# A change to a kernel

A Trainium2 kernel in raw Bass. Each change is traced through the code before it is run; then its result is given, and at the end why.

## The inputs

From the reference program:

~~~python
kernel_name = 'mk_gnn_ffn_d2_gnn_r32_637e79'
~~~

The reference program's inputs, by name, type and shape:

~~~text
x: float32 [3125, 256]
src: int32 [53125]
dst: int32 [53125]
L0_gnn_W: float32 [256, 256]
L0_gnn_att_src: float32 [4, 64]
L0_gnn_att_dst: float32 [4, 64]
L0_gnn_bias: float32 [256]
L0_ffn_W_gat: float32 [256, 16]
L0_ffn_att_src: float32 [4, 4]
L0_ffn_att_dst: float32 [4, 4]
L0_ffn_b_gat: float32 [16]
L0_ffn_ln_gamma: float32 [16]
L0_ffn_ln_beta: float32 [16]
L0_ffn_W1: float32 [4, 256, 512]
L0_ffn_b1: float32 [4, 512]
L0_ffn_W2: float32 [4, 512, 256]
L0_ffn_b2: float32 [4, 256]
L0_ffn_edge_index: int32 [2, 32768]
L1_gnn_W_in: float32 [256, 256]
L1_gnn_b_in: float32 [256]
L1_gnn_W_agg: float32 [3, 256, 256]
L1_gnn_W_self: float32 [3, 256, 256]
L1_gnn_b_hid: float32 [3, 256]
L1_gnn_W_out: float32 [256, 256]
L1_gnn_b_out: float32 [256]
L1_ffn_router_w: float32 [8, 256]
L1_ffn_w1: float32 [8, 256, 256]
L1_ffn_b1: float32 [8, 256]
L1_ffn_w2: float32 [8, 256, 256]
L1_ffn_b2: float32 [8, 256]
~~~

## The kernel

This version passes the check below. Parts that the changes do not touch are left out, as marked.

~~~python
import numpy as np
import concourse.bass as bass
from concourse import mybir
from contextlib import ExitStack, contextmanager
FP32 = mybir.dt.float32
F32R = mybir.dt.float32r
I32 = mybir.dt.int32
ALU = mybir.AluOpType
ACT = mybir.ActivationFunctionType
AX = mybir.AxisListType.X
RMAX = bass.bass_isa.ReduceOp.max
N, D = 3125, 256
P, T = 125, 25
G, J = 5, 5
HEADS = 4
E1 = 53125
C1 = 416
Q = 4
B1 = C1 // Q
C1P = C1 + 2 * Q
E2 = 32768
C2 = E2 // 128
B2 = C2 // Q
C2P = C2 + 2 * Q
PAD = N
CW = 450
NG = 7
CC = CW * NG
CELLS = (N + 1) * CC
ROWS = N + 1
KQ = 5
MSG = 260
TAB = 264
TRASH_MARK = 1024.0
NOW = 2
LATER = (Q - NOW) * B1
BESIDE = 3
BEFORE = LATER - BESIDE * B2
EXACT = 4096
HALF = CC // 2
MERGES = 2 * T
class Chain:
    def __init__(self, eng, sem):
        self.eng, self.sem, self.base, self.k = eng, sem, 0, 0
    def __call__(self, ins):
        ins.then_inc(self.sem, 1)
        self.k += 1
        self.eng.wait_ge(self.sem, self.base + self.k)
    @contextmanager
    def loop(self, turns, per):
        base, k = self.base, self.k
        with self.eng.Fori(0, turns) as i:
            self.base, self.k = base + (i * per + k), 0
            yield i
            assert self.k == per, (self.k, per)
        self.base, self.k = base, k + turns * per
def build_model(nc, x, src, dst, gat_W, gat_as, gat_ad, gat_b, rt_W, rt_as, rt_ad, rt_b, rt_gamma, rt_beta,
                f0_W1, f0_b1, f0_W2, f0_b2, rt_edges, gn_Win, gn_bin, gn_Wagg, gn_Wself, gn_bhid, gn_Wout,
                gn_bout, f1_router, f1_W1, f1_b1, f1_W2, f1_b2, out):
    ctx = ExitStack()
    with ctx:
        def sb(name, shape, dt=FP32):
            return ctx.enter_context(nc.sbuf_tensor(name, shape, dt))
        def shared(name, shape, later):
            def aligned(n):
                return -(-n // 32) * 32
            sizes = [aligned(4 * int(np.prod(sh[1:]))) for _, sh, _ in later]
            size = max(aligned(4 * int(np.prod(shape[1:]))), sum(sizes))
            with nc.sbuf_tensor(name, [shape[0], size // 4], FP32) as first:
                pass
            views = [sb(n, sh, dt) for n, sh, dt in later]
            if size > sum(sizes):
                sb(name + "_rest", [shape[0], (size - sum(sizes)) // 4])
            return [first] + views
        def sem(name):
            return ctx.enter_context(nc.semaphore(name))
        counts = [nc.dram_tensor(f"counts{k}", [CELLS + 128, 1], FP32).ap() for k in range(2)]
        sums = [nc.dram_tensor(f"sums{k}", [ROWS + 128, MSG], FP32).ap() for k in range(2)]
        tab_src = nc.dram_tensor("tab_src", [ROWS, TAB], FP32).ap()
        rt_src = nc.dram_tensor("rt_src", [N, 24], FP32).ap()
        X = sb("X", [P, T, D])
        BIG1, Z_hi = shared("BIG1", [128, T * TAB], [("Z_hi", [P, T, D], F32R)])
        BIG2, *piece = shared("BIG2", [128, KQ * KQ * CW], [(f"piece{k}", [P, KQ, CW], F32R) for k in range(KQ)])
        XT = sb("XT", [128, 2, CC])
        FW, Z_lo, Wagg = shared("FW", [128, 8192], [("Z_lo", [P, T, D], F32R), ("Wagg", [128, 3, 2, D], FP32)])
        RD = sb("RD", [128, CC])
# ... lines 87 to 100 left out
        bin_T = sb("bin_T", [128, 2])
        bhid_T = sb("bhid_T", [128, 3, 2])
        ident = sb("ident", [128, 128])
        ones = sb("ones", [128, 128])
        lower = sb("lower", [128, 128])
        dupw = sb("dupw", [128, 128])
        tie = sb("tie", [128, 8, 8])
        iota_i = sb("iota_i", [128, P], I32)
        iota_f = sb("iota_f", [128, P])
        pidx_i = sb("pidx_i", [128, 3], I32)
        pidx_f = sb("pidx_f", [128, 3])
        lane = pidx_f[:, 2:3]
        flag = sb("flag", [128, 8], I32)
        stats = sb("stats", [P, T, 6])
        ln = sb("ln", [P, 8, T])
        small = sb("small", [P, 10, T, HEADS])
        amax = sb("amax", [P, 2, HEADS])
        s16 = sb("s16", [P, 3, T, 16])
        tab2 = sb("tab2", [P, T, 24])
# ... lines 120 to 124 left out
        def column(k, dt=FP32):
            first = k * C1P if k < 7 else CC + (k - 7) * C1P
            part = xt_flat[:, first:first + C1P]
            return part if dt == FP32 else part.bitcast(dt)
        e_src, e_dst = column(0, I32), column(1, I32)
        src_f, dst_f, key_f, off_row, off_cell, dst_p, dst_t, div_f = (column(k) for k in range(2, 10))
# ... lines 131 to 134 left out
        hrow = BIG1[0:P, 0:T * D].rearrange("p (t h c) -> p t h c", h=HEADS, c=64)
        def carve(big, at, shape):
            size = int(np.prod(shape))
            names = "abcd"[:len(shape)]
            view = big[:, at:at + size].rearrange(
                f"p ({' '.join(names)}) -> p {' '.join(names)}", **dict(zip(names, shape)))
            return view, at + size
        at = 0
        gath, at = carve(BIG2, at, [2, Q, TAB])
        same, at = carve(BIG2, at, [2, Q, 128])
        msg, at = carve(BIG2, at, [2, Q, MSG])
        msum, at = carve(BIG2, at, [2, Q, MSG])
        samek, at = carve(BIG2, at, [Q, 128])
        diag, at = carve(BIG2, at, [3, Q, 128])
        owner, at = carve(BIG2, at, [Q, 128])
        picked, at = carve(BIG2, at, [Q, T, 8])
        onet, at = carve(BIG2, at, [2, Q, T])
        scr = picked.rearrange("p q t c -> p (q t c)")[:, 0:Q * 128].rearrange("p (q n) -> p q n", q=Q)
        assert at <= KQ * KQ * CW
        slot_i = sb("slot_i", [128, 2, 3, Q], I32)
        slot_f = sb("slot_f", [128, 2, 6, Q])
        late_i = sb("late_i", [128, 2, BESIDE], I32)
        late_f = sb("late_f", [128, 2, BESIDE])
        wgt = sb("wgt", [128, 2, Q, HEADS])
        uve = sb("uve", [128, Q, 8])
        sums_sb = BIG2[0:P, 0:T * MSG].rearrange("p (t h c) -> p t h c", h=HEADS, c=65)
        sums1_sb = FW[0:P, 0:T * MSG]
        kept, _ = carve(FW, T * MSG, [2, 2 * (B1 + 1)])
        at = 0
        gath2, at = carve(BIG1, at, [2, Q, 24])
        onep, at = carve(BIG1, at, [2, Q, P])
        msg2, at = carve(BIG1, at, [Q, 20])
        spread, at = carve(BIG1, at, [2, Q, T, 20])
        pd, at = carve(BIG1, at, [C2P])
        td, at = carve(BIG1, at, [C2P])
        dd, at = carve(BIG1, at, [C2P])
        halves, at = carve(BIG1, at, [C2P])
# ... lines 172 to 175 left out
        hh, at = carve(BIG2, 0, [2, 4, J * P])
# ... lines 177 to 180 left out
        bank = [ctx.enter_context(nc.psum_tensor(f"bank{k}", [128, 512], FP32)) for k in range(8)]
# ... lines 182 to 194 left out
        consts2 = sem("consts2")
# ... lines 196 to 201 left out
        S = [{k: sem(f"{k}_{i}") for k in ("xn", "tr", "xT", "h", "hev")} for i in range(4)]
# ... lines 203 to 205 left out
        f_out = sem("f_out")
        tab_rdy = sem("tab_rdy")
        tab_st = sem("tab_st")
        gidx = sem("gidx")
        gat_s = [sem(f"gathered{s}") for s in range(2)]
        diag_rdy = sem("diag_rdy")
        bc_rdy = sem("bc_rdy")
        prep = sem("prep")
        compared = sem("compared")
        msg_rdy = sem("msg_rdy")
        agg_rdy = sem("agg_rdy")
        msum_rdy = sem("msum_rdy")
        row_sc = [sem(f"row_sc{k}") for k in range(2)]
        cell_sc = [sem(f"cell_sc{k}") for k in range(2)]
        own_rdy = sem("own_rdy")
        pick_mm = sem("pick_mm")
        pick_done = sem("pick_done")
        diag2_rdy = sem("diag2_rdy")
        bc2_rdy = sem("bc2_rdy")
        own2_rdy = sem("own2_rdy")
        pick2_mm = sem("pick2_mm")
        pick2_done = sem("pick2_done")
        mg_ld = [sem(f"mg_ld{k}") for k in range(2)]
        mg_st = [sem(f"mg_st{k}") for k in range(2)]
        mg_sum = sem("mg_sum")
# ... lines 231 to 246 left out
        EX = [{k: sem(f"{k}_e{i}") for k in ("up", "act", "dn", "acc")} for i in range(2)]
# ... lines 248 to 270 left out
        COUNTED = [16 * (1 + NOW * B1 + LATER // 2), 16 * (1 + LATER // 2)]
        LD_GN = 16 * (3 + 3)
# ... lines 273 to 275 left out
        def free(n, j):
            return n + (2 if j == 0 else 1)
        @block.sync
        def _(sp):
# ... lines 280 to 290 left out
            for k in range(2):
                sv = sums[k][0:N, :].rearrange("(p t) c -> p (t c)", t=T)
                for a in range(0, T * MSG, CC):
                    b = min(a + CC, T * MSG)
                    sp.dma_start(sv[:, a:b], zrow[0:P, 0:b - a]).then_inc(z_sums, 16)
                sp.dma_start(sums[k][N:N + 129, :].rearrange("(a b) c -> a (b c)", b=3), zrow[0:43, 0:3 * MSG]).then_inc(z_sums, 16)
            sp.dma_start(tab_src[N:N + 1, :], zrow[0:1, 0:TAB]).then_inc(z_sums, 16)
            def clear_rest(k):
                sp.dma_start(counts[k][N * CC:N * CC + CC + 128, 0].rearrange("(o n) -> o n", n=149), zrow[0:22, 0:149]).then_inc(z_counts[k], 16)
# ... lines 300 to 319 left out
            halves_of = counts[1][0:N * CC, 0].rearrange("(p m n) -> p m n", m=2 * T, n=HALF)
            with sp.Fori(0, 2 * T) as i:
                sp.wait_ge(prep, i * 2 + 1)
                sp.dma_start(halves_of[:, bass.ds(i, 1), :].rearrange("p o n -> p (o n)"), zrow[0:P, 0:HALF]).then_inc(z_counts[1], 16)
            clear_rest(1)
            for k in range(2):
                sp.wait_ge(row_sc[k], 16 * (2 * B1 + k))
            for s in range(2):
                sp.wait_ge(gat_s[s], 64 * (B1 // 2 + 1))
            sp.wait_ge(prep, B1 + 1)
            sp.wait_ge(pick_mm, B1 + 1)
            for k, to in enumerate((BIG2[0:P, 0:T * MSG], sums1_sb)):
                sp.dma_start(to.rearrange("p (t c) -> p t c", c=MSG), sums[k][0:N, :].rearrange("(p t) c -> p t c", t=T)).then_inc(ld_sums, 16)
            sp.wait_ge(rt_tab_rdy, 1)
            sp.dma_start(rt_src.rearrange("(p t) c -> p t c", t=T), tab2[:, :, :]).then_inc(rt_tab_st, 16)
            cells = counts[0][0:N * CC, 0].rearrange("(p k n) -> p k n", k=T, n=CC)
            def stream(q, g):
                for k in range(KQ):
                    if k < KQ - 1:
                        sp.wait_ge(pc_free, q * (KQ - 1) + (k + 1))
                    else:
                        sp.wait_ge(ag_mm, q + 1)
                    sp.dma_start(piece[k][:, :, :].bitcast(FP32), cells[:, KQ * k:KQ * k + KQ, bass.ds(g * CW, CW)]).then_inc(pc_ld[k], 16)
            sp.wait_ge(rt_agg, 2)
            for k in range(2):
# ... lines 345 to 356 left out
            with sp.Fori(0, G) as g:
                def fetch(i):
                    sp.wait_ge(mg_st[i % 2], g * (8 * per) + 16 * (i // 2 + 1))
                    sp.sem_inc(sp_steps, 1)
                    sp.wait_ge(mg_row, g * per + (i + 1))
                    for a, c in ((merge_a, 0), (merge_b, 1)):
                        sp.dma_start(a[i % 2], parts[c][:, bass.ds(g * per + i, 1), :].rearrange("p o n -> p (o n)")).then_inc(mg_ld[i % 2], 16)
                def put(i):
                    sp.wait_ge(mg_sum, g * per + (i + 1))
                    sp.dma_start(parts[0][:, bass.ds(g * per + i, 1), :].rearrange("p o n -> p (o n)"), merge_a[i % 2]).then_inc(mg_st[i % 2], 16)
                fetch(0)
                for i in range(1, per):
# ... lines 369 to 383 left out
            with sp.Fori(0, 3) as l:
                sp.wait_ge(gn_mm, l * NG + 1)
                sp.dma_start(Wself[:, :, :], gn_Wself[bass.ds(l, 1), :, :].rearrange("o (k p) n -> p (o k) n", p=128)).then_inc(ld_wself, 16)
                with sp.Fori(0, NG) as g:
                    stream(l * NG + g, g)
# ... lines 389 to 399 left out
        def _(pool):
# ... lines 401 to 414 left out
            pool.affine_select(out=tie[:, :, :], in_=tie[:, :, :], compare_op=ALU.is_gt, fill=0.0, base=0,
                               pattern=[[1, 8], [-1, 8]], channel_multiplier=0).then_inc(consts, 1)
            pool.iota(iota_i[:, :], pattern=[[1, P]], base=0, channel_multiplier=0).then_inc(consts, 1)
            pool.iota(pidx_i[:, 0:1], pattern=[[0, 1]], base=ROWS, channel_multiplier=1).then_inc(consts, 1)
            pool.iota(pidx_i[:, 1:2], pattern=[[0, 1]], base=CELLS, channel_multiplier=1).then_inc(consts, 1)
            pool.iota(pidx_i[:, 2:3], pattern=[[0, 1]], base=0, channel_multiplier=1).then_inc(consts, 1)
            pool.wait_ge(mx, 1)
            pool.partition_all_reduce(amax[:, 1, :], amax[:, 0, :], P, RMAX).then_inc(mxr, 1)
            def gather(s, j, table, buf, done):
                pool.indirect_dma_start(
                    out=buf[:, s, j, :], out_offset=None, in_=table,
                    in_offset=bass.IndirectOffsetOnAxis(ap=slot_i[:, s, 0, j:j + 1], axis=0)).then_inc(done[s], 16)
            first = (tab_src, gath, gat_s)
            pool.wait_ge(tab_st, 16)
# ... lines 429 to 433 left out
            pool.wait_ge(z_counts[0], 16 * (T + 1))
            def ahead(k, rows, cells):
                if rows:
                    pool.dma_start(sums[k][ROWS:ROWS + 1, :], zrow[0:1, 0:MSG]).then_inc(row_sc[k], 16)
                if cells:
                    pool.dma_start(counts[k][CELLS:CELLS + 128, 0].rearrange("(o n) -> o n", o=1), zrow[0:1, 0:128]).then_inc(cell_sc[k], 16)
            def count(k, cell, number):
                pool.indirect_dma_start(
                    out=counts[k], out_offset=bass.IndirectOffsetOnAxis(ap=cell, axis=0),
                    in_=number, in_offset=None, compute_op=ALU.add).then_inc(cell_sc[k], 16)
            pool.sem_inc(sc_done, 1)
            ahead(0, False, True)
            ahead(1, True, False)
            with pool.Fori(0, B1 // 2) as it:
                for s in range(2):
                    b = it * 2 + s
                    pool.wait_ge(gidx, b + 3)
                    pool.wait_ge(prep, b + 1)
                    pool.wait_ge(msum_rdy, b + 3)
                    pool.wait_ge(cell_sc[0], b * 32 + 16)
                    pool.sem_inc(pool_steps, 1)
                    for j in range(Q):
                        pool.indirect_dma_start(
                            out=sums[j % 2], out_offset=bass.IndirectOffsetOnAxis(ap=slot_i[:, s, 1, j:j + 1], axis=0),
                            in_=msum[:, s, j, :], in_offset=None, compute_op=ALU.add).then_inc(row_sc[j % 2], 16)
                        if j % 2 == 0:
                            count(0, slot_i[:, s, 2, j // 2:j // 2 + 1], slot_f[:, s, 0, j // 2:j // 2 + 1])
                        gather(s, j, *first)
                        pool.wait_ge(row_sc[(j + 1) % 2], b * 32 + 16 * (j // 2 + 1))
                        if j == 1:
                            pool.wait_ge(cell_sc[0], b * 32 + 32)
                        pool.sem_inc(pool_steps, 1)
                        if j == 0:
                            pool.sem_inc(sc_done, 1)
            for s in range(2):
                pool.wait_ge(gat_s[s], 64 * (B1 // 2 + 1))
            pool.wait_ge(z_counts[1], 16 * (2 * T + 1))
            ahead(1, False, True)
            pool.wait_ge(prep, B1 + 1)
            late_base = [16 * (1 + NOW * B1), 16]
            def fetch_late(s, m, n, turn):
                pool.tensor_copy(late_i[:, s, 0:n], kept[:, 0, bass.ds(m, n)])
                pool.tensor_copy(late_f[:, s, 0:n], kept[:, 1, bass.ds(m, n)]).then_inc(late_idx, 1)
                pool.wait_ge(late_idx, turn + 1)
                pool.sem_inc(pool_steps, 1)
            def count_late(s, i, k, earlier):
                pool.wait_ge(cell_sc[k], earlier * 16 + late_base[k])
                pool.sem_inc(pool_steps, 1)
                count(k, late_i[:, s, i:i + 1], late_f[:, s, i:i + 1])
# ... lines 483 to 516 left out
        def _(pe):
            mm = pe.matmul
            pe.wait_ge(consts, 13)
            def tiles(i, product=None, done=None):
                s = S[i]
                pe.sem_inc(s["tr"], 5)
                if product:
                    pe.sem_inc(s["h"], 2)
                with pe.Fori(0, G) as g:
                    def turn(j):
                        n = g * J + j
                        pe.wait_ge(s["xn"], n + 1)
                        pe.wait_ge(s["xT"], free(n, j))
                        for k in range(2):
                            last = pe.transpose(bank[j % 2][:, k * P:(k + 1) * P], xn_s[:, j, k * 128:(k + 1) * 128], ident[0:P, 0:P])
                        last.then_inc(s["tr"], 1)
                    def multiply(j):
                        n = g * J + j
                        pe.wait_ge(s["xT"], n + 3)
                        pe.wait_ge(s["hev"], free(n, j))
                        product(j).then_inc(s["h"], 1)
                    for j in range(J):
                        turn(j)
                        if product and j:
                            multiply(j - 1)
                    if product:
                        multiply(J - 1)
            def with_weights(w, width):
                def product(j):
                    for k in range(2):
                        last = mm(bank[2 + j % 2][0:P, 0:width], xT_s[:, j % 2, k, :], w[:, k, :], start=k == 0, stop=k == 1)
                    return last
                return product
            pe.wait_ge(ld_gat, 64)
            tiles(0, with_weights(Wg, D))
            def spread_numbers(banks):
                for k, bk in banks:
                    last = mm(bank[bk][:, :], ones[:, :], diag[:, k, :, :].rearrange("p q n -> p (q n)"), start=True, stop=True)
                return last
            def pick(b0):
                for j in range(Q):
                    last = mm(bank[b0 + j // 2][:, (j % 2) * T * 8:(j % 2 + 1) * T * 8], owner[0:P, j, :],
                              uv[:, :, :].rearrange("p t c -> p (t c)"), start=True, stop=True)
                return last
            rows = ((0, 0), (1, 1), (2, 6))
            pe.wait_ge(diag_rdy, 1)
            spread_numbers(rows).then_inc(bc_rdy, 1)
            pe.wait_ge(own_rdy, 1)
            pe.wait_ge(compared, 1)
            pick(6).then_inc(pick_mm, 1)
            with pe.Fori(0, B1 // 2) as it:
                for s in range(2):
                    b = it * 2 + s
                    pe.wait_ge(diag_rdy, b + 2)
                    pe.wait_ge(compared, b + 1)
                    pe.wait_ge(pick_done, b + 1)
                    spread_numbers(rows).then_inc(bc_rdy, 1)
                    pe.wait_ge(msg_rdy, b + 1)
                    pe.wait_ge(msum_rdy, b + 2)
                    for j in range(Q):
                        last = mm(bank[2 + j][:, 0:MSG], same[:, s, j, :], msg[:, s, j, :], start=True, stop=True)
                    last.then_inc(agg_rdy, 1)
                    pe.wait_ge(own_rdy, b + 2)
                    pick(6).then_inc(pick_mm, 1)
            pe.wait_ge(ld_rt, 128)
            tiles(1, with_weights(W16, 16))
            for_router = bank[0]
            zero_l, zero_r = RD[:, 0:P], RD[:, 0:T * 20]
            pe.sem_inc(spread_used, 2)
            pe.wait_ge(rt_tab_rdy, 1)
            mm(for_router[0:P, 0:T * 20], zero_l, zero_r, start=True, stop=False, skip_group_check=True).then_inc(rt_agg, 1)
            rows2 = ((0, 1),)
            pe.wait_ge(diag2_rdy, 1)
            spread_numbers(rows2).then_inc(bc2_rdy, 1)
            pe.wait_ge(own2_rdy, 1)
            pick(2).then_inc(pick2_mm, 1)
            pe.wait_ge(diag2_rdy, 2)
            spread_numbers(rows2).then_inc(bc2_rdy, 1)
            with pe.Fori(0, B2 // 2) as it:
                for s in range(2):
                    b = it * 2 + s
                    pe.wait_ge(diag2_rdy, b + 3)
                    pe.wait_ge(own2_rdy, b + 2)
                    spread_numbers(rows2).then_inc(bc2_rdy, 1)
                    pe.wait_ge(pick2_done, b + 1)
                    pick(2).then_inc(pick2_mm, 1)
                    pe.wait_ge(spread_rdy, b + 1)
                    for j in range(Q):
# ... lines 605 to 611 left out
                    def up(e):
                        for m in range(n_m):
                            c = e * n_m + m
                            a = 2 * (c % 2)
                            pe.wait_ge(s["act"], g * (n_e * n_m) + (c + 1))
                            for lo, width, bk in ((0, 3 * P, a), (3 * P, 2 * P, a + 1)):
                                for k in range(2):
                                    last = mm(bank[bk][:, 0:width], w1[:, e, k, m * 128:(m + 1) * 128],
                                              XT[:, k, bass.ds(g * (J * P) + lo, width)], start=k == 0, stop=k == 1)
                            last.then_inc(s["up"], 1)
                    def down(e):
                        pe.wait_ge(s["act"], g * (n_e * n_m) + ((e + 1) * n_m + 2))
                        for j in range(J):
                            c = e * J + j
                            pe.wait_ge(s["acc"], g * (n_e * J) + (c + 1))
                            for m in range(n_m):
                                last = mm(bank[4 + c % 2][0:P, 0:D], hh[:, e % 2, m, j * P:(j + 1) * P], w2[:, e, m, :],
                                          start=m == 0, stop=m == n_m - 1)
                            last.then_inc(s["dn"], 1)
# ... lines 631 to 642 left out
            with pe.Fori(0, NG) as g:
                pe.wait_ge(deg_ev, g + 1)
                mm(bank[7][:, 0:CW], ones[0:P, :], RD[0:P, bass.ds(g * CW, CW)], start=True, stop=True).then_inc(deg_mm, 1)
            pe.wait_ge(ld_gn, LD_GN)
            pe.wait_ge(ld_win, 16)
# ... lines 648 to 656 left out
            def tile_cols(k, t):
                return XT[:, k, 0:N].rearrange("p (a t) -> p t a", t=T)[:, t, :]
            pe.wait_ge(rd_done, 1)
            largest = pe.value_load(flag[0:1, 0:1])
            with pe.Fori(0, 3) as l:
# ... lines 662 to 670 left out
                with pe.Fori(0, NG) as g:
                    q = l * NG + g
                    def aggregate(dt):
                        for k in range(KQ):
                            pe.wait_ge(pc_ld[k], q * 16 + 16)
                            for r in range(KQ):
                                t = KQ * k + r
                                for f in range(2):
                                    for z in (Z_hi, Z_lo):
                                        last = mm(bank[4 + f][:, 0:CW], z[:, t, f * 128:(f + 1) * 128].bitcast(dt), piece[k][:, r, :].bitcast(dt),
                                                  start=t == 0 and z is Z_hi, stop=t == T - 1 and z is Z_lo)
                            last.then_inc(pc_free if k < KQ - 1 else ag_mm, 1)
                    pe.wait_ge(ag_read, q + 1)
                    pe.sem_inc(pe_steps, 1)
# ... lines 685 to 706 left out
        def _(act):
            step = Chain(act, act_chain)
            fn = act.activation
            def root(i):
                act.wait_ge(ln_var, i + 1)
                fn(ln[:, 3, :], ln[:, 2, :], ACT.Sqrt).then_inc(ln_std, 1)
            def tiles(i, wide=None, store=None):
                s = S[i]
                act.sem_inc(s["xT"], 2)
                if store:
                    act.sem_inc(s["hev"], 2)
                with act.Fori(0, G) as g:
                    def copy(j):
                        n = g * J + j
                        act.wait_ge(s["tr"], n + 6)
                        if store:
                            act.wait_ge(s["h"], free(n, j))
                        got = bank[j % 2][:, 0:2 * P].rearrange("p (k n) -> p k n", k=2)
                        if wide:
                            last = fn(wide(n), got, ACT.Copy)
                        if store:
                            last = fn(xT_s[:, j % 2, :, :], got, ACT.Copy)
                        last.then_inc(s["xT"], 1)
                    def take(j):
                        n = g * J + j
                        act.wait_ge(s["h"], n + 3)
                        store(j, n).then_inc(s["hev"], 1)
                    for j in range(J):
                        copy(j)
                        if store and j:
                            take(j - 1)
                    if store:
                        take(J - 1)
            root(0)
            tiles(0, store=lambda j, n: fn(tab_h[:, n, :, 0:64], bank[2 + j % 2][0:P, 0:D].rearrange("p (h c) -> p h c", h=HEADS), ACT.Copy))
            def factors():
                for k, scale in ((4, 0.8), (5, 0.2), (6, 0.8), (7, -0.8)):
                    source = small[:, 2 if k < 6 else 3 if k == 6 else 8, :, :]
                    last = fn(small[:, k, :, :], source, ACT.Exp, scale=scale)
                last.then_inc(f_out, 1)
            act.wait_ge(f_in, 1)
            factors()
            act.sem_inc(msum_rdy, 2)
            def diagonals(b, numbers, ready):
                for k, a in enumerate(numbers):
                    for j in range(Q):
                        last = fn(diag[:, k, j, :], ident[:, :], ACT.Copy, scale=a[:, bass.ds(b * Q + j, 1)] if not isinstance(b, int) else a[:, b * Q + j:b * Q + j + 1])
                last.then_inc(ready, 1)
            act.wait_ge(idx_dve, 1)
            act.wait_ge(consts, 13)
            numbers1 = (dst_f, key_f, dst_p)
            diagonals(0, numbers1, diag_rdy)
            with act.Fori(0, B1 // 2) as it:
                for s in range(2):
                    b = it * 2 + s
                    act.wait_ge(bc_rdy, b + 1)
                    diagonals(b + 1, numbers1, diag_rdy)
                    act.wait_ge(agg_rdy, b + 1)
                    act.wait_ge(sc_done, b + 1)
                    for j in range(Q):
                        last = fn(msum[:, s, j, :], bank[2 + j][:, 0:MSG], ACT.Copy)
                    last.then_inc(msum_rdy, 1)
            root(1)
            tmajor = XT[:, :, 0:N].rearrange("p k (t n) -> p k t n", n=P)
            tiles(1, wide=lambda n: tmajor[:, :, n, :],
                  store=lambda j, n: fn(s16[:, 0, n, :], bank[2 + j % 2][0:P, 0:16], ACT.Copy))
            act.wait_ge(f_in, 2)
            factors()
            act.wait_ge(rt_tab_rdy, 1)
            diagonals(0, (pd,), diag2_rdy)
            act.wait_ge(bc2_rdy, 1)
            diagonals(1, (pd,), diag2_rdy)
# ... lines 779 to 782 left out
            act.wait_ge(ln_var, 3)
            fn(ln[:, 3, :], ln[:, 2, :], ACT.Sqrt).then_inc(ln_std, 1)
            act.wait_ge(f_in, 3)
            fn(small[:, 1, :, :], small[:, 1, :, :], ACT.Exp).then_inc(f_out, 1)
            def experts(i, n_e, n_m):
                s = EX[i]
# ... lines 789 to 816 left out
            with act.Fori(0, 3) as l:
                for t in range(T):
                    act.wait_ge(z_mm, l * T + (t + 1))
                    fn(Z_hi[:, t, :], bank[t % 2][0:P, 0:D], ACT.Copy).then_inc(z_hi, 1)
                with act.Fori(0, NG) as g:
                    act.wait_ge(gn_sum, l * NG + g + 2)
# ... lines 823 to 828 left out
            act.wait_ge(f_in, 4)
            fn(gates[:, :, :], gates[:, :, :], ACT.Exp).then_inc(f_out, 1)
            act.wait_ge(ld_f1, LD_F1)
            experts(1, 8, 2)
        @block.vector
        def _(dve):
            step = Chain(dve, dve_chain)
            tt, ts, stt = dve.tensor_tensor, dve.tensor_scalar, dve.scalar_tensor_tensor
            def cast(shape, a, axis):
                return a.unsqueeze(axis).to_broadcast(shape)
            dve.wait_ge(consts, 13)
            dve.tensor_copy(iota_f[:, :], iota_i[:, :])
            step(dve.tensor_copy(pidx_f[:, :], pidx_i[:, :]))
            ts(dupw[:, :], lower[:, :], TRASH_MARK, 1.0, ALU.mult, ALU.add).then_inc(consts2, 1)
            dve.wait_ge(ld_edges, 64)
            dve.tensor_copy(src_f, e_src)
            step(dve.tensor_copy(dst_f, e_dst))
            step(stt(key_f, dst_f, float(CC), src_f, ALU.mult, ALU.add))
            ts(off_row, dst_f, -1.0, pidx_f[:, 0:1], ALU.mult, ALU.add)
            step(ts(off_cell, key_f, -1.0, pidx_f[:, 1:2], ALU.mult, ALU.add))
            def divide(n, p, t, tmp, whole):
                step(ts(tmp, n, 0.5, 1.0 / T, ALU.add, ALU.mult))
                step(ts(tmp, tmp, -0.5, None, ALU.add))
                step(dve.tensor_copy(whole, tmp))
                step(dve.tensor_copy(p, whole))
                step(stt(t, p, -float(T), n, ALU.mult, ALU.add))
                step(ts(tmp, t, float(T), None, ALU.is_ge))
                step(tt(p, p, tmp, ALU.add))
                step(stt(t, tmp, -float(T), t, ALU.mult, ALU.add))
# ... lines 858 to 874 left out
            def rsqrt(i):
                dve.wait_ge(ln_std, i + 1)
                step(dve.reciprocal(ln[:, 4, :], ln[:, 3, :]))
                step(tt(ln[:, 4, :], ln[:, 4, :], ln[:, 2, :], ALU.mult))
                step(tt(ln[:, 4, :], ln[:, 4, :], ln[:, 3, :], ALU.add))
                step(dve.reciprocal(ln[:, 4, :], ln[:, 4, :]))
                step(ts(ln[:, 5, :], ln[:, 4, :], 2.0, None, ALU.mult))
            def normalised(i, g):
                for j in range(J):
                    n = g * J + j
                    dve.wait_ge(S[i]["tr"], n + 1)
                    ts(xn_s[:, j, :], X[:, n, :], ln[:, 0, bass.ds(n, 1)], ln[:, 5, bass.ds(n, 1)],
                       ALU.subtract, ALU.mult).then_inc(S[i]["xn"], 1)
            def heads(k):
                return small[:, k, :, :]
            def factors(turn):
                dve.tensor_reduce(amax[:, 0, :], heads(0).rearrange("p t h -> p h t"), AX, ALU.max).then_inc(mx, 1)
                dve.wait_ge(mxr, turn)
                top = cast([P, T, HEADS], amax[:, 1, :], 1)
                tt(heads(2), heads(0), top, ALU.subtract)
                step(tt(heads(3), heads(1), top, ALU.add))
                step(ts(heads(8), heads(3), 0.0, None, ALU.max))
                ts(heads(3), heads(3), 0.0, None, ALU.min).then_inc(f_in, 1)
                dve.wait_ge(f_out, turn)
                dve.tensor_copy(uv[:, :, 0:4], heads(6))
# ... lines 900 to 917 left out
            dve.wait_ge(S[0]["hev"], T + 2)
            dve.tensor_copy(tab[:, :, MSG:TAB], heads(4))
            dve.tensor_copy(tab_h[:, :, :, 64], heads(5))
            part = tab_h[:, :, :, 0:64]
            step(tt(part, part, cast([P, T, HEADS, 64], heads(5), 3), ALU.mult))
            dve.sem_inc(tab_rdy, 1)
            def numbers(s, b, e, ready):
                cols = bass.ds(b * Q, Q) if not isinstance(b, int) else slice(b * Q, b * Q + Q)
                dve.tensor_copy(slot_i[:, s, 0, :], e[:, cols]).then_inc(ready, 1)
            def owners(b, bk, t, ready, s):
                cols = bass.ds(b * Q, Q) if not isinstance(b, int) else slice(b * Q, b * Q + Q)
                ts(owner[0:P, :, :], bank[bk][0:P, :].rearrange("p (q n) -> p q n", q=Q), lane[0:P, 0:1], None, ALU.is_equal).then_inc(ready, 1)
                return tt(onet[:, s, :, :], cast([128, Q, T], iota_f[:, 0:T], 1), cast([128, Q, T], t[:, cols], 2), ALU.is_equal)
            def pick(b0, done, s):
                for h in range(2):
                    last = tt(picked[:, 2 * h:2 * h + 2, :, :], bank[b0 + h][:, 0:2 * T * 8].rearrange("p (q t c) -> p q t c", q=2, t=T),
                              cast([128, 2, T, 8], onet[:, s, 2 * h:2 * h + 2, :], 3), ALU.mult)
                step(last)
                dve.sem_inc(done, 1)
                step(dve.tensor_reduce(uve[:, :, :], picked.rearrange("p q t c -> p q c t"), AX, ALU.add))
            def weights(s, factors):
                step(tt(wgt[:, s, :, :], factors, uve[:, :, 0:4], ALU.mult))
                step(tt(wgt[:, s, :, :], wgt[:, s, :, :], uve[:, :, 4:8], ALU.max))
            def prepare(s, b):
                cols = bass.ds(b * Q, Q) if not isinstance(b, int) else slice(b * Q, b * Q + Q)
                shape = [128, Q, 128]
                f = lambda k: slot_f[:, s, k, :]
                owners(b, 6, dst_t, own_rdy, s)
                tt(same[:, s, :, :], bank[0][:, :].rearrange("p (q n) -> p q n", q=Q), cast(shape, dst_f[:, cols], 2), ALU.is_equal)
                step(tt(samek, bank[1][:, :].rearrange("p (q n) -> p q n", q=Q), cast(shape, key_f[:, cols], 2), ALU.is_equal))
                dve.sem_inc(compared, 1)
                tt(scr, same[:, s, :, :], cast(shape, lower[:, :], 1), ALU.mult)
                step(tt(samek, samek, cast(shape, dupw[:, :], 1), ALU.mult))
                dve.tensor_reduce(f(1), scr, AX, ALU.add)
                step(dve.tensor_reduce(f(4), samek, AX, ALU.add))
                stt(f(2), f(1), 0.0, off_row[:, cols], ALU.is_gt, ALU.mult)
                step(stt(f(3), f(4), TRASH_MARK, off_cell[:, cols], ALU.is_ge, ALU.mult))
            def post(s, b):
                f = lambda k: slot_f[:, s, k, :]
                dve.wait_ge(sc_done, b + 1)
                dve.tensor_copy(f(0)[:, 0:NOW], f(4)[:, 0:NOW])
                dve.tensor_copy(kept[:, 1, bass.ds(b * NOW, NOW)], f(4)[:, NOW:Q])
                tt(kept[:, 0, bass.ds(b * NOW, NOW)], f(3)[:, NOW:Q], key_f[:, bass.ds(b * Q + NOW, NOW)], ALU.add)
                tt(slot_i[:, s, 1, :], f(2), dst_f[:, bass.ds(b * Q, Q)], ALU.add)
                tt(slot_i[:, s, 2, 0:NOW], f(3)[:, 0:NOW], key_f[:, bass.ds(b * Q, NOW)], ALU.add).then_inc(prep, 1)
            numbers(0, 0, e_src, gidx)
            numbers(1, 1, e_src, gidx)
            dve.wait_ge(bc_rdy, 1)
            dve.wait_ge(consts2, 1)
            prepare(0, 0)
            with step.loop(B1 // 2, 16) as it:
                for s in range(2):
                    b = it * 2 + s
                    dve.wait_ge(pick_mm, b + 1)
                    pick(6, pick_done, s)
                    dve.wait_ge(gat_s[s], it * 64 + 64)
                    numbers(s, b + 2, e_src, gidx)
                    weights(s, gath[:, s, :, MSG:TAB])
                    dve.wait_ge(msum_rdy, b + 1)
                    tt(msg[:, s, :, :].rearrange("p q (h c) -> p q h c", c=65),
                       gath[:, s, :, 0:MSG].rearrange("p q (h c) -> p q h c", c=65),
                       cast([128, Q, HEADS, 65], wgt[:, s, :, :], 3), ALU.mult).then_inc(msg_rdy, 1)
                    post(s, b)
                    dve.wait_ge(bc_rdy, b + 2)
                    prepare(1 - s, b + 1)
            dve.sem_inc(prep, 1)
            dve.wait_ge(ld_sums, 32)
            dve.wait_ge(tab_st, 16)
            tot = BIG2[0:P, 0:T * MSG]
            step(tt(tab_h, tab_h, cast([P, T, HEADS, 65], heads(9), 3), ALU.mult))
            step(tt(tot, tot, sums1_sb, ALU.add))
            step(tt(sums_sb, sums_sb, tab_h, ALU.add))
            step(ts(heads(4), sums_sb[:, :, :, 64], 1e-30, None, ALU.max))
            step(dve.reciprocal(heads(5), heads(4)))
            step(tt(hrow, sums_sb[:, :, :, 0:64], cast([P, T, HEADS, 64], heads(5), 3), ALU.mult))
            step(tt(hid1, hid1, cast([P, T, D], row_b[:, :], 1), ALU.add))
            flat = lambda a: a.rearrange("p t c -> p (t c)")
            step(stt(flat(X[:, :, :]), flat(hid1), 0.0, flat(X[:, :, :]), ALU.max, ALU.add))
            dve.sem_inc(sums_free, 1)
            norm_stats(1)
# ... lines 998 to 1051 left out
            step(dve.tensor_reduce(ln[:, 1, :], sq, AX, ALU.add))
            ts(ln[:, 2, :], ln[:, 1, :], 1.0 / 16, 1e-5, ALU.mult, ALU.add).then_inc(ln_var, 1)
            rsqrt(2)
            step(tt(dev, dev, cast([P, T, 16], ln[:, 5, :], 2), ALU.mult))
# ... lines 1056 to 1081 left out
            def experts(i, n_e):
# ... lines 1083 to 1087 left out
                with step.loop(G, 0) as g:
                    for e in range(n_e):
                        for j in range(J):
# ... lines 1091 to 1093 left out
                            if e:
                                dve.wait_ge(s["acc"], g * (n_e * J) + (c - J + 3))
                            stt(X[:, n, :], bank[4 + c % 2][0:P, 0:D], gates[:, n, e:e + 1], X[:, n, :], ALU.mult, ALU.add).then_inc(s["acc"], 1)
                dve.wait_ge(s["acc"], G * n_e * J + 2)
            dve.wait_ge(ld_f0, LD_F0)
# ... lines 1099 to 1166 left out
_INS = ["x", "src", "dst", "L0_gnn_W", "L0_gnn_att_src", "L0_gnn_att_dst", "L0_gnn_bias", "L0_ffn_W_gat",
# ... lines 1168 to 1171 left out
def kernel(**inputs):
# ... lines 1173 to 1178 left out
    for name in _INS:
# ... lines 1180 to 1184 left out
        args.append(nc.dram_tensor(f"in_{name}", a.shape, _mybir.dt.from_np(a.dtype), kind="ExternalInput").ap())
    out = nc.dram_tensor("out_0", (N, D), _mybir.dt.float32, kind="ExternalOutput").ap()
# ... lines 1187 to 1190 left out
~~~

## The check

Each version is built for the chip and then run in the instruction-level simulator with its race detector on. The run must end, and the outputs must be finite and agree with the reference within bounds. A version can fail by a data race, a semaphore race, a deadlock, NaN or inf, wrong values, a read of memory that it has not written, or a refusal by the build. The simulator fills memory that was never written with NaN and refuses most reads of bytes that still belong to an earlier tile.

## Change 1, to the kernel above

~~~diff
--- before.py
+++ after.py
@@ -43,9 +43,13 @@
     def __init__(self, eng, sem):
         self.eng, self.sem, self.base, self.k = eng, sem, 0, 0
     def __call__(self, ins):
+        self.need(self.mark(ins))
+    def mark(self, ins):
         ins.then_inc(self.sem, 1)
         self.k += 1
-        self.eng.wait_ge(self.sem, self.base + self.k)
+        return self.k
+    def need(self, k):
+        self.eng.wait_ge(self.sem, self.base + k)
     @contextmanager
     def loop(self, turns, per):
         base, k = self.base, self.k
@@ -107,6 +111,7 @@
         tie = sb("tie", [128, 8, 8])
         iota_i = sb("iota_i", [128, P], I32)
         iota_f = sb("iota_f", [128, P])
+        middle = sb("middle", [128, 8])
         pidx_i = sb("pidx_i", [128, 3], I32)
         pidx_f = sb("pidx_f", [128, 3])
         lane = pidx_f[:, 2:3]
@@ -145,11 +150,12 @@
         msg, at = carve(BIG2, at, [2, Q, MSG])
         msum, at = carve(BIG2, at, [2, Q, MSG])
         samek, at = carve(BIG2, at, [Q, 128])
-        diag, at = carve(BIG2, at, [3, Q, 128])
+        diag, at = carve(BIG2, at, [2, Q, 128])
         owner, at = carve(BIG2, at, [Q, 128])
         picked, at = carve(BIG2, at, [Q, T, 8])
         onet, at = carve(BIG2, at, [2, Q, T])
-        scr = picked.rearrange("p q t c -> p (q t c)")[:, 0:Q * 128].rearrange("p (q n) -> p q n", q=Q)
+        scr, _ = carve(FW, 0, [Q, 128])
+        far, _ = carve(FW, Q * 128, [Q, 128])
         assert at <= KQ * KQ * CW
         slot_i = sb("slot_i", [128, 2, 3, Q], I32)
         slot_f = sb("slot_f", [128, 2, 6, Q])
@@ -218,6 +224,7 @@
         row_sc = [sem(f"row_sc{k}") for k in range(2)]
         cell_sc = [sem(f"cell_sc{k}") for k in range(2)]
         own_rdy = sem("own_rdy")
+        far_rdy = sem("far_rdy")
         pick_mm = sem("pick_mm")
         pick_done = sem("pick_done")
         diag2_rdy = sem("diag2_rdy")
@@ -558,26 +565,31 @@
                     last = mm(bank[b0 + j // 2][:, (j % 2) * T * 8:(j % 2 + 1) * T * 8], owner[0:P, j, :],
                               uv[:, :, :].rearrange("p t c -> p (t c)"), start=True, stop=True)
                 return last
-            rows = ((0, 0), (1, 1), (2, 6))
+            rows = ((0, 0), (1, 1))
+            pe.sem_inc(agg_rdy, 1)
             pe.wait_ge(diag_rdy, 1)
             spread_numbers(rows).then_inc(bc_rdy, 1)
             pe.wait_ge(own_rdy, 1)
+            pick(6).then_inc(pick_mm, 1)
+            pe.wait_ge(diag_rdy, 2)
             pe.wait_ge(compared, 1)
-            pick(6).then_inc(pick_mm, 1)
+            pe.wait_ge(far_rdy, 1)
+            spread_numbers(rows).then_inc(bc_rdy, 1)
             with pe.Fori(0, B1 // 2) as it:
                 for s in range(2):
                     b = it * 2 + s
-                    pe.wait_ge(diag_rdy, b + 2)
-                    pe.wait_ge(compared, b + 1)
+                    pe.wait_ge(diag_rdy, b + 3)
+                    pe.wait_ge(compared, b + 2)
+                    pe.wait_ge(far_rdy, b + 2)
+                    spread_numbers(rows).then_inc(bc_rdy, 1)
+                    pe.wait_ge(own_rdy, b + 2)
                     pe.wait_ge(pick_done, b + 1)
-                    spread_numbers(rows).then_inc(bc_rdy, 1)
+                    pick(6).then_inc(pick_mm, 1)
                     pe.wait_ge(msg_rdy, b + 1)
                     pe.wait_ge(msum_rdy, b + 2)
                     for j in range(Q):
                         last = mm(bank[2 + j][:, 0:MSG], same[:, s, j, :], msg[:, s, j, :], start=True, stop=True)
                     last.then_inc(agg_rdy, 1)
-                    pe.wait_ge(own_rdy, b + 2)
-                    pick(6).then_inc(pick_mm, 1)
             pe.wait_ge(ld_rt, 128)
             tiles(1, with_weights(W16, 16))
             for_router = bank[0]
@@ -754,14 +766,26 @@
                 last.then_inc(ready, 1)
             act.wait_ge(idx_dve, 1)
             act.wait_ge(consts, 13)
-            numbers1 = (dst_f, key_f, dst_p)
+            act.wait_ge(consts2, 1)
+            numbers1 = (dst_f, key_f)
+            def distances():
+                fn(far[0:P, :, :].rearrange("p q n -> p (q n)"), bank[0][0:P, :], ACT.Abs, bias=middle[0:P, 0:1]).then_inc(far_rdy, 1)
             diagonals(0, numbers1, diag_rdy)
+            act.wait_ge(bc_rdy, 1)
+            distances()
+            diagonals(1, numbers1, diag_rdy)
+            act.wait_ge(bc_rdy, 2)
+            act.wait_ge(own_rdy, 1)
+            distances()
             with act.Fori(0, B1 // 2) as it:
                 for s in range(2):
                     b = it * 2 + s
-                    act.wait_ge(bc_rdy, b + 1)
-                    diagonals(b + 1, numbers1, diag_rdy)
-                    act.wait_ge(agg_rdy, b + 1)
+                    act.wait_ge(bc_rdy, b + 2)
+                    diagonals(b + 2, numbers1, diag_rdy)
+                    act.wait_ge(bc_rdy, b + 3)
+                    act.wait_ge(own_rdy, b + 2)
+                    distances()
+                    act.wait_ge(agg_rdy, b + 2)
                     act.wait_ge(sc_done, b + 1)
                     for j in range(Q):
                         last = fn(msum[:, s, j, :], bank[2 + j][:, 0:MSG], ACT.Copy)
@@ -839,6 +863,7 @@
             dve.wait_ge(consts, 13)
             dve.tensor_copy(iota_f[:, :], iota_i[:, :])
             step(dve.tensor_copy(pidx_f[:, :], pidx_i[:, :]))
+            ts(middle[:, 0:1], lane, -float(T), -float(T // 2), ALU.mult, ALU.add)
             ts(dupw[:, :], lower[:, :], TRASH_MARK, 1.0, ALU.mult, ALU.add).then_inc(consts2, 1)
             dve.wait_ge(ld_edges, 64)
             dve.tensor_copy(src_f, e_src)
@@ -928,30 +953,41 @@
                 cols = bass.ds(b * Q, Q) if not isinstance(b, int) else slice(b * Q, b * Q + Q)
                 ts(owner[0:P, :, :], bank[bk][0:P, :].rearrange("p (q n) -> p q n", q=Q), lane[0:P, 0:1], None, ALU.is_equal).then_inc(ready, 1)
                 return tt(onet[:, s, :, :], cast([128, Q, T], iota_f[:, 0:T], 1), cast([128, Q, T], t[:, cols], 2), ALU.is_equal)
-            def pick(b0, done, s):
+            def pick_product(b0, s):
                 for h in range(2):
                     last = tt(picked[:, 2 * h:2 * h + 2, :, :], bank[b0 + h][:, 0:2 * T * 8].rearrange("p (q t c) -> p q t c", q=2, t=T),
                               cast([128, 2, T, 8], onet[:, s, 2 * h:2 * h + 2, :], 3), ALU.mult)
-                step(last)
+                return step.mark(last)
+            def pick_sum():
+                return step.mark(dve.tensor_reduce(uve[:, :, :], picked.rearrange("p q t c -> p q c t"), AX, ALU.add))
+            def pick(b0, done, s):
+                step.need(pick_product(b0, s))
                 dve.sem_inc(done, 1)
-                step(dve.tensor_reduce(uve[:, :, :], picked.rearrange("p q t c -> p q c t"), AX, ALU.add))
+                step.need(pick_sum())
             def weights(s, factors):
                 step(tt(wgt[:, s, :, :], factors, uve[:, :, 0:4], ALU.mult))
                 step(tt(wgt[:, s, :, :], wgt[:, s, :, :], uve[:, :, 4:8], ALU.max))
-            def prepare(s, b):
-                cols = bass.ds(b * Q, Q) if not isinstance(b, int) else slice(b * Q, b * Q + Q)
-                shape = [128, Q, 128]
-                f = lambda k: slot_f[:, s, k, :]
-                owners(b, 6, dst_t, own_rdy, s)
-                tt(same[:, s, :, :], bank[0][:, :].rearrange("p (q n) -> p q n", q=Q), cast(shape, dst_f[:, cols], 2), ALU.is_equal)
-                step(tt(samek, bank[1][:, :].rearrange("p (q n) -> p q n", q=Q), cast(shape, key_f[:, cols], 2), ALU.is_equal))
-                dve.sem_inc(compared, 1)
-                tt(scr, same[:, s, :, :], cast(shape, lower[:, :], 1), ALU.mult)
-                step(tt(samek, samek, cast(shape, dupw[:, :], 1), ALU.mult))
-                dve.tensor_reduce(f(1), scr, AX, ALU.add)
-                step(dve.tensor_reduce(f(4), samek, AX, ALU.add))
-                stt(f(2), f(1), 0.0, off_row[:, cols], ALU.is_gt, ALU.mult)
-                step(stt(f(3), f(4), TRASH_MARK, off_cell[:, cols], ALU.is_ge, ALU.mult))
+            def columns(b):
+                return bass.ds(b * Q, Q) if not isinstance(b, int) else slice(b * Q, b * Q + Q)
+            shape1 = [128, Q, 128]
+            def compare_cells(b):
+                dve.wait_ge(bc_rdy, b + 1)
+                tt(samek, bank[1][:, :].rearrange("p (q n) -> p q n", q=Q), cast(shape1, key_f[:, columns(b)], 2), ALU.is_equal)
+            def compare_rows(s, b):
+                dve.wait_ge(far_rdy, b + 1)
+                return step.mark(tt(same[:, s, :, :], bank[0][:, :].rearrange("p (q n) -> p q n", q=Q), cast(shape1, dst_f[:, columns(b)], 2), ALU.is_equal))
+            def weigh(s):
+                tt(scr, same[:, s, :, :], cast(shape1, lower[:, :], 1), ALU.mult)
+                return step.mark(tt(samek, samek, cast(shape1, dupw[:, :], 1), ALU.mult))
+            def number(s):
+                dve.tensor_reduce(slot_f[:, s, 1, :], scr, AX, ALU.add)
+                return step.mark(dve.tensor_reduce(slot_f[:, s, 4, :], samek, AX, ALU.add))
+            def speak(s, b):
+                stt(slot_f[:, s, 2, :], slot_f[:, s, 1, :], 0.0, off_row[:, columns(b)], ALU.is_gt, ALU.mult)
+                return step.mark(stt(slot_f[:, s, 3, :], slot_f[:, s, 4, :], TRASH_MARK, off_cell[:, columns(b)], ALU.is_ge, ALU.mult))
+            def own(s, b):
+                ts(owner[0:P, :, :], far[0:P, :, :], float(T // 2) + 0.5, None, ALU.is_lt).then_inc(own_rdy, 1)
+                tt(onet[:, s, :, :], cast([128, Q, T], iota_f[:, 0:T], 1), cast([128, Q, T], dst_t[:, columns(b)], 2), ALU.is_equal)
             def post(s, b):
                 f = lambda k: slot_f[:, s, k, :]
                 dve.wait_ge(sc_done, b + 1)
@@ -962,24 +998,46 @@
                 tt(slot_i[:, s, 2, 0:NOW], f(3)[:, 0:NOW], key_f[:, bass.ds(b * Q, NOW)], ALU.add).then_inc(prep, 1)
             numbers(0, 0, e_src, gidx)
             numbers(1, 1, e_src, gidx)
-            dve.wait_ge(bc_rdy, 1)
             dve.wait_ge(consts2, 1)
-            prepare(0, 0)
+            compare_cells(0)
+            step.need(compare_rows(0, 0))
+            dve.sem_inc(compared, 1)
+            step.need(weigh(0))
+            step.need(number(0))
+            own(0, 0)
+            step.need(speak(0, 0))
             with step.loop(B1 // 2, 16) as it:
                 for s in range(2):
                     b = it * 2 + s
                     dve.wait_ge(pick_mm, b + 1)
-                    pick(6, pick_done, s)
+                    got = pick_product(6, s)
+                    compare_cells(b + 1)
+                    step.need(got)
+                    dve.sem_inc(pick_done, 1)
+                    got = pick_sum()
+                    dve.wait_ge(agg_rdy, b + 1)
+                    cmp = compare_rows(1 - s, b + 1)
+                    step.need(cmp)
+                    dve.sem_inc(compared, 1)
+                    cmp = weigh(1 - s)
+                    step.need(got)
                     dve.wait_ge(gat_s[s], it * 64 + 64)
                     numbers(s, b + 2, e_src, gidx)
-                    weights(s, gath[:, s, :, MSG:TAB])
+                    got = step.mark(tt(wgt[:, s, :, :], gath[:, s, :, MSG:TAB], uve[:, :, 0:4], ALU.mult))
+                    step.need(cmp)
+                    cmp = number(1 - s)
+                    step.need(got)
+                    got = step.mark(tt(wgt[:, s, :, :], wgt[:, s, :, :], uve[:, :, 4:8], ALU.max))
+                    own(1 - s, b + 1)
+                    step.need(got)
                     dve.wait_ge(msum_rdy, b + 1)
                     tt(msg[:, s, :, :].rearrange("p q (h c) -> p q h c", c=65),
                        gath[:, s, :, 0:MSG].rearrange("p q (h c) -> p q h c", c=65),
                        cast([128, Q, HEADS, 65], wgt[:, s, :, :], 3), ALU.mult).then_inc(msg_rdy, 1)
+                    step.need(cmp)
+                    cmp = speak(1 - s, b + 1)
                     post(s, b)
-                    dve.wait_ge(bc_rdy, b + 2)
-                    prepare(1 - s, b + 1)
+                    step.need(cmp)
             dve.sem_inc(prep, 1)
             dve.wait_ge(ld_sums, 32)
             dve.wait_ge(tab_st, 16)
~~~

### Trace

1. The diff, hunk by hunk.
- `Chain`: split into `mark` and `need`; `step(x)` is unchanged.
- New tensor `middle` [128, 8].
- `diag` shrinks to two planes; `scr` and the new `far` move to FW words 0..511 and 512..1023.
- New semaphore `far_rdy`.
- PE: bank 6 leaves `rows`; `agg_rdy` is pre-incremented; one more spread in the prologue; the loop order is spread, pick, aggregate.
- ACT: `distances()` reads `bank[0]` and writes `far`; diagonals run two batches ahead.
- DVE: writes `middle`; `prepare` is split, with new waits on `far_rdy` and `agg_rdy`, and is interleaved with the pick.

2. Chain count. Marks per batch: `pick_product`, `pick_sum`, `compare_rows`, `weigh`, wgt mult, `number`, wgt max, `speak` = 8. Two batches give 16, which satisfies `step.loop(B1 // 2, 16)`. B1 = 104, so b = 0..103.

3. Numbering. Spread n, for n = 0..105, raises `bc_rdy` to n+1. Distances n raises `far_rdy` to n+1. Diagonals n raises `diag_rdy` to n+1. `compare_rows` n raises `compared` to n+1 for n = 0..104, and `own` n raises `own_rdy` likewise. Pick n raises `pick_mm` to n+1. Aggregate b raises `agg_rdy` to b+2. The last diagonals (105) read columns 420..423, inside C1P = 424. Their content is decided by left-out lines; `numbers(s, b + 2, ...)` reads `e_src` there, and `dst_f` and `key_f` are written over the whole column.

4. Deadlock? In the prologue, diagonals 0 leads to spread 0 and distances 0. DVE then compares 0 and runs `own(0, 0)`; PE runs pick 0 and spread 1 (diag 2, compared 1, far 1); ACT runs distances 1. At b = 0:
- DVE needs `pick_mm` 1, `bc_rdy` 2, `agg_rdy` 1 (pre-increment) and `far_rdy` 2. All are met.
- ACT writes diagonals 2. PE spread 2 needs diag 3, compared 2 and far 2. Pick 1 needs `own_rdy` 2 and `pick_done` 1.
- The aggregate needs `msg_rdy` 1 and `msum_rdy` 2 (pre-incremented). `post(0,0)` needs `sc_done` 1 (pre-incremented).
- ACT evacuates at `agg_rdy` 2, giving `msum_rdy` 3, which releases Pool.

At b = 103 PE needs diag 106, compared 105, far 105 and own 105. ACT needs bc 106, own 105 and agg 105. All are produced, so no cycle forms.

5. Banks 0 and 1. Spread n+1 waits for `compared` n+1 and `far_rdy` n+1. `compared` follows `step.need(cmp)`, and `compare_cells` n precedes `compare_rows` n on the DVE queue, the pattern on which one increment covers a run of reads. Can ACT and DVE read bank 0 together? The Trainium skill, PSUM — Partial Sum Buffer, counts two reading engines on one bank as a collision. `dve.wait_ge(far_rdy, b + 1)` puts DVE after distances n, and distances n+1 follows spread n+1, which follows `compared`. `compare_cells` reads bank 1 only, which ACT does not touch in this loop.

6. The tail of bank 0. Distances 105 reads bank 0 after spread 105. The next writer is `tiles(1)`, whose transpose into `bank[0]` waits for `s["xn"]`. That wait lies behind DVE's `ld_sums` wait, which follows SP's `row_sc` totals, which follow `msum_rdy` 106, raised by ACT after distances 105. The same chain orders the load into `sums1_sb` (FW words 0..6499) after the last write of `far`. DVE's reads of `far` and `scr` precede `dve.sem_inc(prep, 1)`, which SP awaits at B1+1.

7. `far`. Distances n+1 waits for `own_rdy` n+1, which is raised on the very instruction that reads `far` n. `own` n follows the `far_rdy` n+1 wait inside `compare_rows`. `kept` starts at word 6500, so it is clear of both views. Earlier use of FW words 0..1023 would be in left-out lines. `middle` is written before the instruction that raises `consts2`, which ACT now awaits, and `lane` is ready after `step(...pidx_f...)`.

8. `owner`. `own` n+1 overwrites what pick n read; DVE waited for `pick_mm` b+1 at the top of the trip. Pick n+1 waits for `own_rdy` b+2. Banks 6 and 7 are rewritten only after `pick_done` b+1, which follows `step.need(got)`. The value is |dst − 25·lane − 12| < 12.5, true exactly for dst in 25·lane..25·lane+24, so it matches the old comparison, and PAD = 3125 matches no lane below 125. The Trainium skill, ScalarE: Activation LUTs, lists abs in every table set with a budget of 1 ULP, far within the margin of 0.5. A PSUM input with an SBUF bias pointer is legal on ACT.

9. `same[1-s]`. `compare_rows(1 - s, b + 1)` overwrites the slot aggregate b−1 read. `agg_rdy` b+1 is exactly that aggregate. Aggregate b+1 reads it after `compared` b+2, awaited in PE trip b.

10. Same-engine pairs on DVE. The Trainium skill, VectorE: DVE Perf Modes, warns that a read after a write on DVE needs a semaphore.
- `pick_sum` reads `picked` after `need(got)`.
- `weigh` reads `same` and `samek` after `need(cmp)`; `samek` was written earlier than the marked instruction.
- `number` follows the need on `weigh`, and `speak` follows the need on `number`.
- The wgt mult follows the need on `pick_sum`, and `msg` follows the need on the max.
- `onet[1-s]` from `own` is read in the next trip, after the closing need on `speak`, a later instruction.
- `compare_cells(b + 1)` rewrites `samek`, last read by `number` in the previous trip, which was awaited.
- `post(s, b)` reads `slot_f[s]`, whose `speak` was awaited a trip earlier; `number(1 - s)` rewrites slots that `post(b-1)` read, with needs on later marks between.

11. Gathers and Pool. `numbers(s, b + 2)` raises `gidx` b+3, which lets Pool overwrite `gath[s]`, still to be read by the wgt mult and `msg`. Does anything hold Pool? `pool.wait_ge(prep, b + 1)` comes from `post`, after `msg`, and `msum_rdy` b+3 follows aggregate b. Pool's `count` reads `slot_f[s, 0]`, written only in `post` under the unchanged `sc_done` wait; planes 1 to 4 are not read by Pool. `msg[s]` still waits for `msum_rdy` b+1, the evacuation of aggregate b−2.

12. `diag`. Diagonals b+2 waits for `bc_rdy` b+2, which is spread b+1, its last reader. The router stage uses plane 0 only. At the end `pick_mm` reaches 105 = B1+1, as SP expects, and spread 105, the last reader of `diag` in BIG2 before the router stage, precedes pick 104 on PE.

13. Semaphore races? `agg_rdy`'s pre-increment comes before spread 0, which DVE and ACT see through `bc_rdy` before waiting on it. Each new semaphore has one incrementing engine. The `sem_inc` of `compared` and `pick_done` each follow a wait on completion.

14. No fault was found in the printed lines. The riskiest new access is ACT's read of `bank[0]` between PE's spread and DVE's compare, closed by `dve.wait_ge(far_rdy, b + 1)` and `pe.wait_ge(far_rdy, b + 2)`. The residual risk is a race on FW from a left-out early use. The version should pass.

Verdict before the run: it passes the check (chance of passing: 77 in 100).

### Result

The version failed with a semaphore race.

~~~text
SemaphoreRace: Pool (I-532) waits for semaphore $152 prep >= 104, which can be met by DVE (I-4107) (incremented it to 104) and also by DVE (I-4113) (incremented it to 105): on hardware the wait may pass after either.
~~~

## Trying a fix

Pool's `pool.wait_ge(prep, b + 1)` asks for 104 at b = 103. `post(1, 103)` raises `prep` to 104 on its last `tt` (DVE I-4107); `dve.sem_inc(prep, 1)` raises it to 105 (DVE I-4113). Before the change, `prepare` after `post` waited on marks of later DVE instructions, so `post` had ended. The change places `speak` before `post`, and the closing `step.need(cmp)` covers only `speak`. The bare increment is therefore ordered neither after the counted increment nor after Pool's wait. It also announces `kept` to Pool before its last writes are known to have ended. A repair can await `post`'s completion before the bare increment. Waiting for `prep` at B1 there does exactly that, once, without changing the interleaving. The bare increments of `compared` and `pick_done` already follow suitable waits.

~~~diff
--- before.py
+++ after.py
@@ -1039,4 +1039,5 @@
                     post(s, b)
                     step.need(cmp)
+            dve.wait_ge(prep, B1)
             dve.sem_inc(prep, 1)
             dve.wait_ge(ld_sums, 32)
~~~

The 104 `post` calls raise `prep` to B1, so the new wait can be met, and only then does DVE issue the increment to 105. That orders it after the increment Pool counts and after the writes to `kept`. No count or space total changes, and the wait adds no cycle, since `post` needs nothing from behind it. The remaining risk is a second race, hidden so far, in the uneven marks or in a left-out use of FW. Chance of passing: 88 in 100.

The patched version passed the check.

The pass confirms that `dve.wait_ge(prep, B1)` closes the reported race; the patched version was not run on a chip. The patch cures the fault, giving up only the freedom to signal before `post` ends. Placing `speak` after `post` would also do.

Two statements are wrong. "covers only `speak`": the wait also covers the DVE instructions before it. "announces `kept` to Pool": Pool awaits B1 + 1 = 105, which needs all 104 `post` increments.

## Why change 1 failed

The Trainium skill, PSUM — Partial Sum Buffer, gives the rule: a semaphore op on the sequencer waits only for earlier instructions to be dispatched, not completed. The bare increment can thus stand in for the last `post`'s own.

A chip could be harmed (not run): Pool could scatter with stale `slot_i` indices, since its `msum_rdy` wait follows `msg`, not `post`.

The trace in hindsight. Step 13 audited only some increments: "The `sem_inc` of `compared` and `pick_done` each follow a wait on completion." It never put that test to `dve.sem_inc(prep, 1)`, an unchanged line whose predecessors had changed. "Each new semaphore has one incrementing engine" left out old semaphores, and one engine does not order a `sem_inc` after an earlier compute instruction's `then_inc` that it has neither waited for nor drained.

Step 11 said `pool.wait_ge(prep, b + 1)` "comes from `post`". That holds for b = 0..102 but is not assured at b = 103, and the last trip was not run for `prep`. Step 6 quoted the `sem_inc` but looked only at SP's wait for B1 + 1, which needs both increments and so cannot be met early.

Listing the waits removed with `prepare` would have exposed the gap. The other counts (16 marks, `bc_rdy` 106, `msum_rdy` 106, `pick_mm` 105) recount correctly.

To carry over. When waits are detached from their instructions or a loop body is reordered, check every bare `sem_inc` on a semaphore that also gets `then_inc`, unchanged lines included. For each wait that does not count the bare increment, that increment must be ordered after the increments the wait does count, or after the wait itself; otherwise the wait can be met early.
